# A change to a kernel

A Trainium2 kernel in raw Bass. Each change is traced through the code before it is run; then its result is given, and at the end why.

## The inputs

From the reference program:

~~~python
kernel_name = 'mk_gnn_preln_d1_gnn_r8_87a6ae'
_drawn_inputs = setup_inputs
def setup_inputs(seed: int=0):
    np.random.seed(seed)
    _w = jnp.asarray
    def _rec_inputs():
        import jax
        import jax.numpy as jnp
        _gk = jax.random.key(seed)
        x = -0.0005121 + 1.001 * jax.random.normal(jax.random.fold_in(_gk, 1), (6250, 64), jnp.float32)
        src = jax.random.randint(jax.random.fold_in(_gk, 2), (200000,), 0, 6250, jnp.int32)
        dst = jax.random.randint(jax.random.fold_in(_gk, 3), (200000,), 0, 6250, jnp.int32)
        _o = jnp.argsort(dst, stable=True)
        src = src[_o]
        dst = dst[_o]
        edge_attr_64 = -7.08334e-05 + 0.999895 * jax.random.normal(jax.random.fold_in(_gk, 11), (200000, 64), jnp.float32)
        return (x, src, dst, edge_attr_64)
    x, src, dst, edge_attr_64 = _rec_inputs()
    def _L0_gnn_setup():
        import jax, jax.numpy as jnp
        import numpy as np
        N_BONDS = 6250
        N_EDGES = 75000
        BOND_DIM = 64
        SPH_DIM = 64
        UNITS = 64
        key = jax.random.key(seed)
        k1, k2, k3, k4, k5 = jax.random.split(key, 5)
        bond_features = jax.random.normal(k1, (N_BONDS, BOND_DIM), dtype=jnp.float32)
        edges_sph_features = jax.random.normal(k2, (N_EDGES, SPH_DIM), dtype=jnp.float32)
        seg = jnp.sort(jax.random.randint(k3, (N_EDGES,), 0, N_BONDS, dtype=jnp.int32))
        nbr = jax.random.randint(k4, (N_EDGES,), 0, N_BONDS, dtype=jnp.int32)
        edges_neighbor = jnp.stack([seg, nbr], axis=1)
        kernel = jax.random.normal(k5, (BOND_DIM + SPH_DIM, UNITS), dtype=jnp.float32) * 0.05
        bias = jnp.zeros((UNITS,), dtype=jnp.float32)
        return {'bond_features': bond_features, 'edges_sph_features': edges_sph_features, 'edges_neighbor': edges_neighbor, 'kernel': kernel, 'bias': bias}
    _L0_gnn_all = _L0_gnn_setup()
    _L0_gnn_in = {k: v for k, v in _L0_gnn_all.items() if k in ('kernel', 'bias')}
    del _L0_gnn_all
    return {'x': x, 'src': src, 'dst': dst, 'edge_attr_64': edge_attr_64, 'L0_gnn_kernel': _L0_gnn_in['kernel'], 'L0_gnn_bias': _L0_gnn_in['bias']}
def setup_inputs(seed=0):
    import zlib
    import numpy as np
    out = dict(_drawn_inputs(seed))
    spreads = {'L0_gnn_bias': (0.0, 0.426)}
    factors = {}
    for name, (base, spread) in spreads.items():
        noise = np.random.default_rng([zlib.crc32(name.encode()), seed]).standard_normal(out[name].shape)
        drawn = base * np.exp(spread * noise) if base else spread * noise
        out[name] = jnp.asarray(drawn.astype(out[name].dtype))
    for name, factor in factors.items():
        out[name] = (out[name] * factor).astype(out[name].dtype)
    return out
~~~

## The kernel

This version passes the check below. Parts that the changes do not touch are left out, as marked.

~~~python
import concourse.bass as bass
from concourse import mybir
from contextlib import ExitStack
N_NODES, N_EDGES, F, P = 6250, 200000, 64, 128
BLOCKS = -(-N_NODES // P)
LAST = N_NODES - (P - 1) * BLOCKS
PARTS = ((0, LAST), (LAST, BLOCKS))
WIDE = 112
HW_ROWS = P * BLOCKS
PAIR = 2 * F
PAIRS = -(-BLOCKS // 2)
GROUP = 512 // PAIR
GROUPS = -(-PAIRS // GROUP)
STORE_AT = 5
CHUNK_J = 8
CHUNK = CHUNK_J * P
CHUNKS = N_EDGES // CHUNK
REST = N_EDGES - CHUNKS * CHUNK
REST_P = REST // CHUNK_J
TURNS = (CHUNKS + 1) // 2
SPAN = 63
HML = 3 * F
BUCKETS, NODES = 25, 250
EACH = 3
ROWS = (2 * P + BUCKETS * (EACH - 1)) // EACH
SLOTS = EACH * ROWS
SLOT0 = -P
SIDE = P // 2
QS = CHUNK_J // 2
TWOS = 2 * QS
SENT = 7 * P // 8
EDGE_W = F + 1
PARTS_W = 3 * EDGE_W
ROW_USED = EACH * PARTS_W
ROW_W = ROW_USED + 3
IDS = BUCKETS + 1
NEVER = 1000.0
UNITS = 24
CAP = UNITS * P
ZONE_U = 3
FEWEST = CAP - ZONE_U * P
MOST_IN_TWO = -(-2 * P // EACH)
STRIDE = CAP + (TWOS + 1) * MOST_IN_TWO
REGION0 = TWOS * P
BIN_ROWS = REGION0 + BUCKETS * STRIDE
ZERO_BY = 2
MAGIC = 1.5 * 2.0 ** 23
HALF = NODES // 2
COLS = 2 * P
UNIT_GROUPS = ((0, 8), (8, 16), (16, UNITS))
GROUPS_2 = len(UNIT_GROUPS)
B_PIECES = (0, 30, 58, 80, 92, TURNS)
W_B = (CHUNKS + 1) * BUCKETS * CHUNK_J // 2
W_LN = BLOCKS * F
W_TMP = TWOS * BUCKETS
W_YIN = UNITS * ROW_W // 2
W_HOT = [(u1 - u0) * EACH * COLS // 2 for u0, u1 in UNIT_GROUPS]
W_TAB = (CHUNKS + 1) * CHUNK_J
W_ZT = QS * P
W_ROWS = QS * ROW_W // 2
W_SPAN = QS * P // 2
W_HW3 = BLOCKS * HML // 2
W_ALL = max(2 * W_YIN + sum(W_HOT), W_B + W_LN + 6 * W_TMP)
W_PICK = CHUNK_J * SLOTS // 2
W_PARTS = 3 * CHUNK_J * EDGE_W
TABLES = 2 * QS
def gnn_kernel(nc, x, src, dst, attr, kern, bias, out):
    fp32, bf16, i32 = mybir.dt.float32, mybir.dt.bfloat16, mybir.dt.int32
    ALU, ACT, AX = mybir.AluOpType, mybir.ActivationFunctionType, mybir.AxisListType
# ... lines 70 to 75 left out
    with ctx:
        def sb(name, shape, dt):
            return ctx.enter_context(nc.sbuf_tensor(name, shape, dt))
        def sem(name):
            return ctx.enter_context(nc.semaphore(name))
# ... lines 81 to 94 left out
        before = sb("before", [P, P], bf16)
# ... lines 96 to 149 left out
        in_parts = [turn_parts[:, b * W_PARTS:(b + 1) * W_PARTS] for b in range(2)]
        parts = [t.rearrange("p (m j w) -> p m j w", m=3, j=CHUNK_J) for t in in_parts]
        upper = [t.bitcast(bf16).rearrange("p (m j w d) -> p m j w d", m=3, j=CHUNK_J, d=2)[:, :, :, :, 1]
                 for t in in_parts]
        tables = turn_parts[0:TURNS, 0:2 * TABLES * P].rearrange("g (n i) -> g n i", i=P)
# ... lines 155 to 170 left out
            "p (n m d) -> p n m d", m=COLS, d=2) for g in range(GROUPS_2)]
        keys = [sb(f"keys{b}", [P, UNITS // 2, EACH, 2], bf16) for b in range(2)]
        in_run = shared[:, hot_at:hot_at + (CHUNKS + 1) * CHUNK_J].rearrange("p (c j) -> p c j", j=CHUNK_J)
        f_same = shared[:, 0:CHUNK].rearrange("p (j e) -> p j e", e=P)
        f_earlier = shared[:, CHUNK:2 * CHUNK].rearrange("p (j e) -> p j e", e=P)
        f_turned = shared[0:F, 2 * CHUNK:3 * CHUNK].rearrange("p (j e) -> p j e", e=P)
        f_at = 3 * CHUNK
        f_attr, f_hw, f_y = (shared[:, f_at + i * CHUNK_J * F:f_at + (i + 1) * CHUNK_J * F].rearrange(
            "p (j f) -> p j f", f=F) for i in range(3))
        f_at += 3 * CHUNK_J * F
        f_hw3 = shared[:, f_at:f_at + CHUNK_J * HML // 2].bitcast(bf16).rearrange("p (j m) -> p j m", m=HML)
        f_at += CHUNK_J * HML // 2
        f_src, f_move, f_dup = (shared[:, f_at + i * CHUNK_J:f_at + (i + 1) * CHUNK_J] for i in range(3))
        f_to_dst, f_to_src = (shared[:, f_at + (3 + i) * CHUNK_J:f_at + (4 + i) * CHUNK_J].bitcast(i32)
                              for i in range(2))
        ps = ctx.enter_context(nc.psum_tensor("ps", [P, 8, 512], fp32))
        def turned_place(i):
            return ps[:, 2 * i:2 * i + 2, :].rearrange("p a (b c) -> p (a b) c", c=P)
        ps_base = ps[:, 2, 0:2 * TURNS].rearrange("p (g t) -> p g t", g=2)
        ps_count = ps[0:TURNS, 3, 0:TWOS * BUCKETS]
        ps_before = ps[0:TURNS, 2, 256:256 + BUCKETS]
        ps_total = ps[0:1, 2, 320:320 + BUCKETS]
        ps_cover = ps[0:1, 2, 384:385]
        ps_dest = ps[:, 2, 400:400 + QS]
        ps_rank = ps[:, 3, 0:BUCKETS * CHUNK_J].rearrange("p (b j) -> p b j", j=CHUNK_J)
        ps_rows = [ps[:, 4 * i:4 * i + 2, :].rearrange("p a (k c) -> p (a k) c", k=2) for i in range(2)]
        ps_t = ps[:, 6, :].rearrange("p (q e) -> p q e", e=P)
        ps_y = ps[:, 7, :].rearrange("p (q e) -> p q e", e=P)
        ps_bound = ps[:, 0:2, 0:4 * TURNS].rearrange("p a (n t) -> p a n t", t=TURNS)
        ps_step = ps[:, 6:8, 0:4 * TURNS].rearrange("p a (n t) -> p a n t", t=TURNS)
        ps_sum = [ps[:, 2 * b:2 * b + 2, 0:HML] for b in range(2)]
        bins = nc.dram_tensor("bins", [BIN_ROWS, ROW_W], bf16, kind="Internal").ap()
        hw_dram = nc.dram_tensor("hw_dram", [HW_ROWS, HML], bf16, kind="Internal").ap()
        rel_dram = nc.dram_tensor("rel_dram", [TURNS, 2, 2, QS * P], bf16, kind="Internal").ap()
        acc = nc.dram_tensor("acc", [N_NODES + P, F], fp32, kind="Internal").ap()
        rest_clear = sem("rest_clear")
        w_clear = sem("w_clear")
        consts = sem("consts")
        pads_clear = sem("pads_clear")
        nodes_known = sem("nodes_known")
        rows_known = sem("rows_known")
        zero_ready = sem("zero_ready")
        zeroed = sem("zeroed")
        src_in = sem("src_in")
        dst_in = sem("dst_in")
        x_in = [sem(f"x_in{i}") for i in range(2)]
        w_in = sem("w_in")
# ... lines 218 to 246 left out
        bounds_kept = sem("bounds_kept")
        steps_kept = sem("steps_kept")
        ln_centred = sem("ln_centred")
        ln_squared = sem("ln_squared")
        ln_var_ready = sem("ln_var_ready")
        ln_std = sem("ln_std")
        h_ready = sem("h_ready")
        ht_ready = sem("ht_ready")
        ht_kept = sem("ht_kept")
        hw_ready = sem("hw_ready")
        hw_kept = sem("hw_kept")
        hw_stored = sem("hw_stored")
        xb_in = sem("xb_in")
        z_landed = [sem(f"z_landed{b}") for b in range(2)]
        rel_landed = [sem(f"rel_landed{b}") for b in range(2)]
        w_landed = [sem(f"w_landed{b}") for b in range(2)]
        t_ready = sem("t_ready")
        t_kept = sem("t_kept")
        span_ready = sem("span_ready")
        y_ready = sem("y_ready")
        y_kept = sem("y_kept")
        key_ready = sem("key_ready")
        rest_ready = sem("rest_ready")
        low_ready = sem("low_ready")
        rank_ready = sem("rank_ready")
        hits_ready = sem("hits_ready")
        place_ready = sem("place_ready")
        pick_ready = sem("pick_ready")
        near_ready = sem("near_ready")
        dest_ready = sem("dest_ready")
        row_ready = sem("row_ready")
        packed = sem("packed")
        row_kept = sem("row_kept")
        added = [[sem(f"added{b}_{q}") for q in range(QS)] for b in range(2)]
        yin_landed = [[sem(f"yin_landed{b}_{g}") for g in range(GROUPS_2)] for b in range(2)]
        keys_ready = sem("keys_ready")
        n_hot_ready = sem("n_hot_ready")
        group_done = sem("group_done")
        sum_step = sem("sum_step")
        out_ready = sem("out_ready")
        stored = sem("stored")
        covered = sem("covered")
        cover_total = sem("cover_total")
        bad_ready = sem("bad_ready")
        f_x = sem("f_x")
        f_biased = sem("f_biased")
        f_begun = sem("f_begun")
# ... lines 294 to 313 left out
        F_ALL = 16 * CHUNK_J
# ... lines 315 to 320 left out
        def rows_of(t, part):
            b0, b1 = part
            most = t[0:(P - 1) * BLOCKS, :].rearrange("(p b) f -> p b f", b=BLOCKS)[:, b0:b1, :]
            if b0 >= LAST:
                return most, None
            return most, t[(P - 1) * BLOCKS + b0:N_NODES, :].rearrange("(p b) f -> p b f", p=1)
        def until(eng, semaphore, value):
            if not isinstance(value, int) or value > 0:
                eng.wait_ge(semaphore, value)
        def chunks(eng, body, after_first=None):
            for turn in range(2):
                body(turn, 0, P, turn % 2)
                body(turn, 1, P, turn % 2)
                if turn == 0 and after_first:
                    after_first()
            with eng.Fori(1, TURNS // 2 - 1) as two:
                for odd in range(2):
                    body(2 * two + odd, 0, P, odd)
                    body(2 * two + odd, 1, P, odd)
            body(TURNS - 2, 0, P, 0)
            body(TURNS - 2, 1, P, 0)
            body(TURNS - 1, 0, P, 1)
            body(TURNS - 1, 1, REST_P, 1)
        def with_next(turn, b, odd, step):
            if b == 0:
                step(turn, 1, odd)
            elif not (isinstance(turn, int) and turn == TURNS - 1):
                step(turn + 1, 0, 1 - odd)
        def with_second(turn, b, odd, step):
            if not (isinstance(turn, int) and turn == TURNS - 1):
                step(turn + 1, b, 1 - odd)
        def buckets(eng, body):
            body(0, 0, 0)
            with eng.Fori(0, BUCKETS // 2) as r:
                body(2 * r + 1, 1, r)
                body(2 * r + 2, 0, r + 1)
        def further(eng, before, body, after=None):
            eng.wait_ge(bad_ready, 1)
            unfit = eng.value_load(bad[0:1, 0:1], min_val=0, max_val=1)
            with eng.If(unfit > 0):
                if before:
                    before()
                body(0, P)
                with eng.Fori(1, CHUNKS) as c:
                    body(c, P)
                body(CHUNKS, REST_P)
                if after:
                    after()
        block = ctx.enter_context(nc.Block())
        @block.sync
        def _(sp):
# ... lines 372 to 381 left out
            def load_attr(turn, b, n):
                c = turn * 2 + b
                until(sp, t_ready, c - 1)
                piece = attr_rest if n == REST_P else attr_c[c, :, :, :]
                sp.dma_start(attr_in[b][0:n, :, :], piece).then_inc(z_landed[b], 16)
            def load_rel(turn, b):
                until(sp, span_ready, turn * 2 + b - 1)
                for h in range(2):
                    sp.dma_start(rel_in[b][h * SIDE:(h + 1) * SIDE, :],
                                 rel_dram[bass.ds(turn, 1), b, h, :].broadcast_to([SIDE, QS * P])
                                 ).then_inc(rel_landed[b], 16)
            def load_run(turn, b):
                c = turn * 2 + b
                base = sp.value_load(base_row[0:1, bass.ds(c, 1)], min_val=0, max_val=N_NODES - SPAN)
                until(sp, y_ready, c - 1)
                for h in range(2):
                    sp.dma_start(run_in[b][h * SIDE:h * SIDE + SPAN, h, :], hw_dram[bass.ds(base, SPAN), :]
                                 ).then_inc(w_landed[b], 16)
            def load(turn, b, n):
                load_attr(turn, b, n)
                load_rel(turn, b)
                load_run(turn, b)
# ... lines 404 to 441 left out
            def load_bucket(i, b, r):
                at = i * STRIDE + REGION0
                rows = bins[bass.ds(at, CAP), :].rearrange("(p u) c -> p u c", u=UNITS)
                for g, (u0, u1) in enumerate(UNIT_GROUPS):
                    until(sp, group_done, GROUPS_2 * (i - 2) + g + 1)
                    sp.dma_start(yin[b][:, u0:u1, :], rows[:, u0:u1, :]).then_inc(yin_landed[b][g], 16)
            def store_bucket(i):
                sp.wait_ge(out_ready, i + 1)
                rows = out_by_bucket[bass.ds(i, 1), :, :].rearrange("i p c -> (i p) c")
                piece = xb_rows[:, bass.ds(i, 1), :].rearrange("p i c -> p (i c)")
                sp.dma_start(rows[0:WIDE, :], piece[0:WIDE, :]).then_inc(stored, 16)
                sp.dma_start(rows[WIDE:HALF, :], piece[WIDE:HALF, :]).then_inc(stored, 16)
# ... lines 454 to 464 left out
            def begin():
                for p0, p1 in ((0, WIDE), (WIDE, HALF)):
                    sp.dma_start(xb_rows[p0:p1, :, :], x_by_bucket[p0:p1, :, :]).then_inc(f_x, 16)
                sp.wait_ge(f_biased, 1)
                sp.dma_start(acc[0:N_NODES, :].rearrange("(i p h) f -> p i (h f)", p=HALF, h=2),
                             xb_rows).then_inc(f_begun, 16)
            def load_further(c, n):
                until(sp, f_added, F_ALL * c)
                piece = attr_rest if n == REST_P else attr_c[bass.ds(c, 1), :, :, :].rearrange("c p j f -> (c p) j f")
                sp.dma_start(f_attr[0:n, :, :], piece).then_inc(f_landed, 16)
            def give():
                sp.wait_ge(f_added, F_ALL * (CHUNKS + 1))
                sp.dma_start(out, acc[0:N_NODES, :]).then_inc(f_copied, 16)
                sp.wait_ge(f_copied, 16)
            further(sp, begin, load_further, give)
        @block.gpsimd
        def _(pool):
# ... lines 482 to 531 left out
            for g in range(2):
                nc.gpsimd.tensor_tensor(
                    rel_t[:, g, :].rearrange("t (h q p) -> t h q p", h=2, q=QS),
                    chunk_f[0:TURNS, 1, g, :].rearrange("t (p q h) -> t h q p", q=QS, h=2),
                    base_f[0:TURNS, g:g + 1].unsqueeze(2).unsqueeze(3).broadcast_to([TURNS, 2, QS, P]),
                    ALU.subtract).then_inc(rel_ready, 1)
            pool.wait_ge(hw_rest, 2)
            nc.gpsimd.memset(s_bound, NEVER).then_inc(tables_clear, 1)
# ... lines 540 to 544 left out
            for b in range(2):
                nc.gpsimd.memset(parts[b][:, 1:3, :, F:EDGE_W], 0.0).then_inc(pads_clear, 1)
            def scatter(turn, b, n, odd):
                c = turn * 2 + b
                pool.wait_ge(row_ready, c + 1)
                for q in range(QS):
                    pool.wait_ge(row_kept, QS * c + q + 1)
                    until(pool, added[b][q], 16 * turn)
                    pool.nop(nofuse=True)
                    nc.gpsimd.indirect_dma_start(
                        out=bins[:, :],
                        out_offset=bass.IndirectOffsetOnAxis(ap=to_row[odd][b][0:SENT, q:q + 1], axis=0),
                        in_=row_out[b][q][0:SENT, :], in_offset=None).then_inc(added[b][q], 16)
            chunks(pool, scatter)
            def add_further(c, n):
# ... lines 560 to 569 left out
                for j in range(CHUNK_J):
                    until(pool, f_added, F_ALL * c + 16 * j)
                    pool.nop(nofuse=True)
                    nc.gpsimd.indirect_dma_start(
# ... lines 574 to 577 left out
        def _(act):
# ... lines 579 to 588 left out
            act.wait_ge(src_in, 64)
            nc.scalar.copy(chunk_f[0:TURNS, 0, 0, :], src_chunk[0:TURNS, 0, :]).then_inc(src_ready[0], 1)
            for i, (b0, b1) in enumerate(PARTS):
                act.wait_ge(ln_centred, i + 1)
                nc.scalar.square(ln_sq[:, b0:b1, :], ln[:, b0:b1, :]).then_inc(ln_squared, 1)
            turned_to = [tab.rearrange("p (t g) j -> p g j t", g=2) for tab in (tab_src[:, :, :], tab_rel[:, :, :])]
            for i in range(4):
                act.wait_ge(turned, i + 1)
                nc.scalar.copy(turned_to[i // 2][:, i % 2, :, :], turned_place(i)[:, :, 0:TURNS]
                               ).then_inc(turned_kept, 1)
            for i, (b0, b1) in enumerate(PARTS):
                act.wait_ge(ln_var_ready, i + 1)
                nc.scalar.sqrt(ln_rstd[:, b0:b1], ln_var[:, b0:b1]).then_inc(ln_std, 1)
            def keep_hw(g):
                b0, b1 = g * GROUP * 2, min((g + 1) * GROUP * 2, BLOCKS)
                act.wait_ge(hw_ready, g + 1)
                nc.scalar.copy(hw[:, b0:b1, :].rearrange("p b f -> p (b f)"),
                               ps[:, 6 + g % 2, 0:(b1 - b0) * F]).then_inc(hw_kept, 1)
            for g in range(GROUPS):
                n = min(GROUP, PAIRS - g * GROUP)
                rows = PAIR if g < GROUPS - 1 else F
                act.wait_ge(ht_ready, g + 1)
                nc.scalar.copy(ht[0:rows, g * GROUP:g * GROUP + n, :].rearrange("p t c -> p (t c)"),
                               ps[0:rows, g % 2, 0:n * P]).then_inc(ht_kept, 1)
                if g > 0:
                    keep_hw(g - 1)
# ... lines 615 to 618 left out
            for b0, b1 in ((0, at), (at, BLOCKS)):
                nc.scalar.copy(hw3[:, b0:b1, 0:F], hw[:, b0:b1, :]).then_inc(hw_high, 1)
            for i, (b0, b1) in enumerate(((0, at), (at, BLOCKS))):
                act.wait_ge(hw_rest, i + 1)
                nc.scalar.copy(hw3[:, b0:b1, F:2 * F], ln[:, b0:b1, :]).then_inc(hw_mid, 1)
            act.wait_ge(first_known, 2)
            act.wait_ge(tables_clear, 2)
            for part in range(2):
                nc.scalar.copy(s_bound[:, :, part * SIDE:part * SIDE + IDS], first_row[:, :, :]).then_inc(bounds_laid, 1)
            act.wait_ge(steps_turned, 1)
            nc.scalar.copy(t_step[:, :, :].rearrange("p t (a n) -> p a n t", a=2), ps_step).then_inc(steps_kept, 1)
            def keep_t(turn, b, odd):
                c = turn * 2 + b
                act.wait_ge(t_ready, c + 1)
                until(act, y_ready, c - 1)
                nc.scalar.copy(zt[b], ps_t).then_inc(t_kept, 1)
            def keep_y(turn, b, odd):
                c = turn * 2 + b
                act.wait_ge(y_ready, c + 1)
                until(act, packed, QS * (c - 1))
                nc.scalar.copy(parts[b][:, 0, :, 0:F], ps_y.rearrange("p q (h f) -> p (q h) f", h=2)).then_inc(y_kept, 1)
                nc.scalar.copy(parts[b][:, 0, :, F:EDGE_W],
                               tab_key[:, bass.ds(c, 1), :].rearrange("p c (j a) -> p (c j) a", a=1)
                               ).then_inc(key_ready, 1)
            def keep(turn, b, n, odd):
                c = turn * 2 + b
                with_next(turn, b, odd, keep_y)
                with_second(turn, b, odd, keep_t)
                for q in range(QS):
                    act.wait_ge(packed, QS * c + q + 1)
                    until(act, added[b][q], 16 * turn)
                    if isinstance(c, int) and c == 0 and q == 0:
                        act.wait_ge(pads_clear, 1)
                    nc.scalar.copy(row_out[b][q][0:ROWS, 0:ROW_USED].rearrange("p (k w) -> p k w", w=PARTS_W),
                                   ps_rows[q % 2][0:ROWS, 0:EACH, 0:PARTS_W]).then_inc(row_kept, 1)
            act.wait_ge(hw_stored, 32)
            keep_t(0, 0, 0)
            keep_t(0, 1, 0)
            keep_y(0, 0, 0)
            chunks(act, keep)
            def take_keys(i, b, r):
                for g, (u0, u1) in enumerate(UNIT_GROUPS):
                    act.wait_ge(yin_landed[b][g], 16 * (r + 1))
                    until(act, n_hot_ready, GROUPS_2 * (i - 1) + 1)
                    nc.scalar.copy(keys[b][:, u0 // 2:u1 // 2, :, :],
                                   yin[b][:, u0:u1, 0:ROW_USED].rearrange("p (r d) (k w) -> p r k d w", d=2, w=PARTS_W
                                                                          )[:, :, :, :, F]).then_inc(keys_ready, 1)
            buckets(act, take_keys)
            def keep_further(c, n):
                act.wait_ge(f_turned_ready, c + 1)
                nc.scalar.copy(f_turned[:, :, 0:n], turned_place(2)[0:F, :, 0:n]).then_inc(f_turned_kept, 1)
                act.wait_ge(f_summed, c + 1)
                nc.scalar.copy(f_y[0:n, :, :], ps[0:n, 7, :].rearrange("p (j f) -> p j f", f=F)).then_inc(f_kept, 1)
            further(act, None, keep_further)
        @block.vector
        def _(vec):
            links = [0]
            def link(ins):
                links[0] += 1
                ins.then_inc(dve, 1)
                vec.wait_ge(dve, links[0])
            nc.vector.memset(cover[:, :], 0.0)
            for i, (b0, b1) in enumerate(PARTS):
# ... lines 682 to 685 left out
            for b0, b1 in PARTS:
                nc.vector.tensor_tensor(ln[:, b0:b1, :], xres[:, b0:b1, :],
                                        ln_m[:, b0:b1].unsqueeze(2).broadcast_to([P, b1 - b0, F]),
                                        ALU.subtract).then_inc(ln_centred, 1)
            vec.wait_ge(src_in, 64)
            nc.vector.tensor_copy(chunk_f[0:TURNS, 0, 1, :], src_chunk[0:TURNS, 1, :]).then_inc(src_ready[1], 1)
# ... lines 692 to 731 left out
            link(nc.vector.tensor_tensor(tab_rel[:, :, :], tab_rel[:, :, :],
                                         base_b[:, :].unsqueeze(2).broadcast_to([P, CHUNKS + 1, CHUNK_J]),
                                         ALU.subtract))
            at = STORE_AT * GROUP * 2
            for i, (b0, b1) in enumerate(((0, at), (at, BLOCKS))):
                vec.wait_ge(hw_high, i + 1)
                nc.vector.tensor_tensor(ln[:, b0:b1, :], hw[:, b0:b1, :], hw3[:, b0:b1, 0:F],
                                        ALU.subtract).then_inc(hw_rest, 1)
            for i, (b0, b1) in enumerate(((0, at), (at, BLOCKS))):
                vec.wait_ge(hw_mid, i + 1)
                nc.vector.tensor_tensor(hw3[:, b0:b1, 2 * F:HML], ln[:, b0:b1, :], hw3[:, b0:b1, F:2 * F],
                                        ALU.subtract).then_inc(hw_low, 1)
            vec.wait_ge(counts_ready, 1)
            link(nc.vector.tensor_scalar(counted, ps_count, 1.0, 1.0 / EACH, ALU.add, ALU.mult))
# ... lines 746 to 758 left out
            first = first_row[:, :, 0:BUCKETS]
            nc.vector.tensor_tensor(rows2, sums2, rows2, ALU.subtract)
            nc.vector.tensor_tensor(first, sums1, rows1, ALU.subtract).then_inc(first_known, 1)
            nc.vector.tensor_copy(first_row[:, :, BUCKETS:IDS], sums1[:, :, BUCKETS - 1:BUCKETS]).then_inc(first_known, 1)
            vec.wait_ge(first_known, 1)
# ... lines 764 to 776 left out
            link(nc.vector.tensor_tensor(to_dest[:, :, 0:BUCKETS], rows2.rearrange("g b t -> g t b"), first,
                                         ALU.subtract))
            step_f = shared[0:TURNS, W_B + W_LN + 3 * W_TMP:W_B + W_LN + 3 * W_TMP + TWOS * IDS].rearrange(
                "g (t i) -> g t i", i=IDS)
            nc.vector.tensor_copy(step_f[:, :, 0:1], to_dest[:, :, 0:1])
            link(nc.vector.tensor_tensor(step_f[:, :, 1:IDS], to_dest[:, :, 1:IDS], to_dest[:, :, 0:BUCKETS],
                                         ALU.subtract))
            link(nc.vector.tensor_copy(step_high[:, :, :], step_f))
            vec.wait_ge(tables_clear, 2)
            nc.vector.tensor_copy(s_step[:, :, 0:IDS], step_high[:, :, :]).then_inc(steps_laid, 1)
            nc.vector.tensor_tensor(s_step[:, :, SIDE:SIDE + IDS], step_f, step_high[:, :, :], ALU.subtract
                                    ).then_inc(steps_laid, 1)
            link(nc.vector.tensor_scalar(fit[:, 0:BUCKETS], ps_total, float(FEWEST), float(CAP), ALU.max, ALU.min))
            link(nc.vector.tensor_tensor(fit[:, 0:BUCKETS], fit[:, 0:BUCKETS], ps_total, ALU.is_equal))
            nc.vector.tensor_reduce(fit[:, BUCKETS:BUCKETS + 1], fit[:, 0:BUCKETS], AX.X, ALU.add)
            def spread(turn, b, odd):
                c = turn * 2 + b
                vec.wait_ge(rel_landed[b], 32 * (turn + 1))
                until(vec, y_ready, c - 1)
                nc.vector.tensor_scalar(span_t[b], rel_in[b], span_no[:, 0:1], None, ALU.is_equal).then_inc(span_ready, 1)
            def compare_rows(turn, b, odd):
                c = turn * 2 + b
                until(vec, dest_ready, c - 1)
                bound = t_bound[:, bass.ds(turn, 1), b * QS:(b + 1) * QS].rearrange("p t (a d) -> p (t a) d", d=2)
                nc.vector.tensor_tensor(near[b][:, :, :, :], bound.unsqueeze(2).broadcast_to([P, QS // 2, ROWS, 2]),
                                        iota_row[:, :, :].unsqueeze(1).broadcast_to([P, QS // 2, ROWS, 2]),
                                        ALU.is_le).then_inc(near_ready, 1)
            def prepare(turn, b, odd):
                c = turn * 2 + b
                vec.wait_ge(rank_ready, c + 1)
                nc.vector.tensor_tensor(hits[:, :, :], ps_rank,
                                        hot[:, bass.ds(c, 1), :, :].rearrange("p c b j -> p (c b) j"),
                                        ALU.mult).then_inc(hits_ready, 1)
                vec.wait_ge(y_kept, c + 1)
                nc.vector.tensor_tensor(parts[b][:, 1, :, 0:F], parts[b][:, 0, :, 0:F], upper[b][:, 0, :, 0:F],
                                        ALU.subtract).then_inc(rest_ready, 1)
                vec.wait_ge(hits_ready, c + 1)
                with nc.allow_low_precision(reason="whole numbers under 256"):
                    nc.vector.tensor_reduce(place[:, :, :, :].rearrange("p h a d -> p (a d) h"),
                                            hits[:, :, :].rearrange("p b (x h) -> p x h b", h=2), AX.X, ALU.add
                                            ).then_inc(place_ready, 1)
                vec.wait_ge(rest_ready, c + 1)
                nc.vector.tensor_tensor(parts[b][:, 2, :, 0:F], parts[b][:, 1, :, 0:F], upper[b][:, 1, :, 0:F],
                                        ALU.subtract).then_inc(low_ready, 1)
                vec.wait_ge(place_ready, c + 1)
                until(vec, packed, QS * (c - 1))
                if isinstance(c, int) and c == 0:
                    vec.wait_ge(zeroed, 16 * BUCKETS)
                    vec.wait_ge(src_used, 1)
                for h in range(2):
                    for a in range(QS // 2):
                        nc.vector.tensor_tensor(pick[b][:, h * 2 + a, :, :], iota_slot[:, :, :],
                                                place[:, h, a, :].unsqueeze(1).broadcast_to([P, SLOTS, 2]),
                                                ALU.is_equal).then_inc(pick_ready, 1)
                vec.wait_ge(dest_ready, c + 1)
                for q in range(QS):
                    until(vec, added[b][q], 16 * (turn - 1))
                nc.vector.tensor_scalar(to_row[odd][b][0:ROWS, :], ps_dest[0:ROWS, :], row_no[0:ROWS, 0:1],
                                        None, ALU.add).then_inc(row_ready, 1)
            def prepare_later(turn, b, n, odd):
                with_second(turn, b, odd, spread)
                with_next(turn, b, odd, prepare)
                with_second(turn, b, odd, compare_rows)
            def add_bias():
                vec.wait_ge(bias_in, 16)
                vec.wait_ge(xb_in, 32)
                link(nc.vector.tensor_tensor(xb.rearrange("p i h f -> p (i h) f"), xb.rearrange("p i h f -> p (i h) f"),
                                             bias_b[0:HALF, :].unsqueeze(1).broadcast_to([HALF, 2 * BUCKETS, F]),
                                             ALU.add))
            vec.wait_ge(consts, 3)
            vec.wait_ge(bounds_turned, 1)
            nc.vector.tensor_copy(t_bound[:, :, :].rearrange("p t (a n) -> p a n t", a=2), ps_bound).then_inc(bounds_kept, 1)
            vec.wait_ge(rows_known, 1)
            vec.wait_ge(bounds_kept, 1)
            compare_rows(0, 0, 0)
            spread(0, 0, 0)
            spread(0, 1, 0)
            prepare(0, 0, 0)
# ... lines 855 to 867 left out
            def finish(i, b):
                vec.wait_ge(group_done, GROUPS_2 * i + GROUPS_2)
                piece = xb[:, bass.ds(i, 1), :, :].rearrange("p i h f -> p (i h) f")
                for s in range(3):
                    last = nc.vector.tensor_tensor(piece, piece, ps_sum[b][0:HALF, :, s * F:(s + 1) * F], ALU.add)
                    if s < 2:
                        last.then_inc(sum_step, 1)
                        vec.wait_ge(sum_step, 2 * i + s + 1)
                last.then_inc(out_ready, 1)
            def hot_bucket(i, b, r):
                for g, (u0, u1) in enumerate(UNIT_GROUPS):
                    many = (u1 - u0) // 2 * EACH
                    vec.wait_ge(keys_ready, GROUPS_2 * i + g + 1)
                    until(vec, group_done, GROUPS_2 * (i - 1) + g + 1)
                    nc.vector.tensor_tensor(node_hot[g],
                                            iota_node[:, :, :].unsqueeze(1).broadcast_to([P, many, COLS, 2]),
# ... lines 884 to 892 left out
            def begin():
                vec.wait_ge(f_x, 32)
                nc.vector.tensor_tensor(xb.rearrange("p i h f -> p (i h) f"), xb.rearrange("p i h f -> p (i h) f"),
                                        bias_b[0:HALF, :].unsqueeze(1).broadcast_to([HALF, 2 * BUCKETS, F]),
                                        ALU.add).then_inc(f_biased, 1)
            def compare_further(c, n):
                until(vec, f_added, F_ALL * c)
                at = bass.ds(c, 1)
                nc.vector.scalar_tensor_tensor(f_src, tab_bucket[:, at, :].rearrange("p c j -> p (c j)"), float(NODES),
# ... lines 902 to 932 left out
                nc.vector.tensor_tensor(f_hw[0:n, :, :], f_hw[0:n, :, :],
                                        ps[0:n, 6, :].rearrange("p (j f) -> p j f", f=F), ALU.add
                                        ).then_inc(f_y_ready, 1)
            further(vec, begin, compare_further)
        @block.tensor
        def _(pe):
# ... lines 939 to 957 left out
            def count(i):
                pe.wait_ge(hot_ready, i + 1)
                for t in range(B_PIECES[i], B_PIECES[i + 1]):
                    for h in range(2):
                        last = nc.tensor.matmul(ps_count.rearrange("g (x q) -> g x q", q=QS),
                                                slide[:, TURNS - 1 - t:2 * TURNS - 1 - t],
                                                hot[:, 2 * t:2 * t + 2, :, :].rearrange("p c b (q h) -> p (c b) q h", h=2
                                                                                        )[:, :, :, h],
                                                start=t == 0 and h == 0, stop=t == TURNS - 1 and h == 1)
                return last
            def turn_h(g):
                until(pe, ht_kept, g - 1)
                for t in range(g * GROUP, min((g + 1) * GROUP, PAIRS)):
                    if t in (0, LAST // 2):
                        pe.wait_ge(h_ready, 1 if t == 0 else 2)
                    pair = ln[:, 2 * t:min(2 * t + 2, BLOCKS), :].rearrange("p b f -> p (b f)")
                    last = nc.tensor.transpose(ps[0:pair.shape[1], g % 2, (t - g * GROUP) * P:][:, 0:P], pair,
                                               ident[:, :])
                last.then_inc(ht_ready, 1)
            def multiply_h(g):
                pe.wait_ge(ht_kept, g + 1)
                if g == 0:
                    pe.wait_ge(w_in, 64)
                    pe.wait_ge(turned_kept, 4)
                until(pe, hw_kept, g - 1)
                for t in range(g * GROUP, min((g + 1) * GROUP, PAIRS)):
                    k = t - g * GROUP
                    n = PAIR if 2 * t + 2 <= BLOCKS else F
                    last = nc.tensor.matmul(ps[:, 6 + g % 2, k * PAIR:k * PAIR + n], ht[0:n, t, :], w_h2[0:n, 0:n],
                                            start=True, stop=True)
                last.then_inc(hw_ready, 1)
            count(0)
            count(1)
            for g in range(GROUPS + 1):
                if g < GROUPS:
                    turn_h(g)
                if g > 0:
                    multiply_h(g - 1)
            count(2)
            count(3)
            count(4).then_inc(counts_ready, 1)
            pe.wait_ge(sums_ready, 1)
            nc.tensor.matmul(ps_before, sooner_f[:, :], sums2[:, :, TWOS - 1], start=True, stop=True)
            nc.tensor.matmul(ps_total, ones[0:TURNS, :], sums2[:, :, TWOS - 1], start=True, stop=True
                             ).then_inc(before_ready, 1)
            pe.wait_ge(first_ready, 2)
            pe.wait_ge(hw_kept, GROUPS)
            def rank(turn, b, odd):
                c = turn * 2 + b
                until(pe, hits_ready, c)
                pe.nop(nofuse=True)
                nc.tensor.matmul(ps_rank, sooner[:, :], hot[:, bass.ds(c, 1), :, :].rearrange("p c b j -> p (c b) j"),
                                 start=True, stop=False)
                by_pair = hot[:, bass.ds(c, 1), :, :].rearrange("p c b (q h) -> p (c b) q h", h=2)
                nc.tensor.matmul(ps_rank.rearrange("p b (q h) -> p b q h", h=2)[:, :, :, 1], ones_b[:, :],
                                 by_pair[:, :, :, 0], start=False, stop=False)
                nc.tensor.matmul(ps_rank, ident_b[0:TURNS, bass.ds(turn, 1)].broadcast_to([TURNS, P]),
                                 first3[:, b, :, :], start=False, stop=True).then_inc(rank_ready, 1)
            def find_rows(turn, b, odd):
                c = turn * 2 + b
                pe.wait_ge(near_ready, c + 1)
                until(pe, row_ready, c)
                if isinstance(c, int) and c == 0:
                    pe.wait_ge(steps_kept, 1)
                pe.nop(nofuse=True)
                for q in range(QS):
                    last = nc.tensor.matmul(ps_dest[0:ROWS, q:q + 1], near[b][:, q // 2, :, q % 2],
                                            t_step[:, bass.ds(turn, 1), b * QS + q:b * QS + q + 1].rearrange(
                                                "p t i -> p (t i)"), start=True, stop=True)
                last.then_inc(dest_ready, 1)
            def turn_attr(turn, b, odd):
                c = turn * 2 + b
                pe.wait_ge(z_landed[b], 16 * (turn + 1))
                until(pe, t_kept, c)
                if isinstance(c, int) and c == 0:
                    pe.wait_ge(steps_kept, 1)
                pe.nop(nofuse=True)
                for q in range(QS):
                    last = nc.tensor.transpose(ps_t[:, q, :], attr_in[b][:, 2 * q:2 * q + 2, :].rearrange("p j f -> p (j f)"),
                                               ident[:, :])
                last.then_inc(t_ready, 1)
            def multiply(turn, b, q):
                c = turn * 2 + b
                if q == 0:
                    pe.wait_ge(t_kept, c + 1)
                    pe.wait_ge(span_ready, c + 1)
                    pe.wait_ge(w_landed[b], 32 * (turn + 1))
                    until(pe, y_kept, c)
                    pe.nop(nofuse=True)
                at = ps_y[:, q, :].rearrange("p (h f) -> p h f", h=2)
                nc.tensor.matmul(ps_y[:, q, :], zt[b][:, q, :], w_attr[:, :], start=True, stop=False)
                for m in range(3):
                    last = nc.tensor.matmul(at, span_t[b][:, q * P:(q + 1) * P], run_in[b][:, :, m * F:(m + 1) * F],
                                            start=False, stop=m == 2)
                if q == QS - 1:
                    last.then_inc(y_ready, 1)
            def pack(turn, b, n, q):
                c = turn * 2 + b
                if q == 0:
                    pe.wait_ge(low_ready, c + 1)
                    pe.wait_ge(key_ready, c + 1)
                    pe.wait_ge(pick_ready, QS * (c + 1))
                    if isinstance(c, int) and c == 0:
                        pe.wait_ge(pads_clear, 3)
                        pe.wait_ge(bounds_kept, 1)
                until(pe, row_kept, QS * c + q - 1)
                pe.nop(nofuse=True)
                for k in range(EACH):
                    for h in range(2):
                        last = nc.tensor.matmul(ps_rows[q % 2][0:ROWS, k, 0:PARTS_W],
                                                pick[b][0:n, h * 2 + q // 2, k * ROWS:(k + 1) * ROWS, q % 2],
                                                upper[b][0:n, :, 2 * q + h, :], start=h == 0, stop=h == 1)
                last.then_inc(packed, 1)
            def chunk(turn, b, n, odd):
                with_second(turn, b, odd, turn_attr)
                with_next(turn, b, odd, rank)
                with_next(turn, b, odd, find_rows)
                for q in range(QS):
                    pack(turn, b, n, q)
                    if q > 0:
                        with_second(turn, b, odd, lambda t, c, o: multiply(t, c, q - 1))
                with_second(turn, b, odd, lambda t, c, o: multiply(t, c, QS - 1))
            rank(0, 0, 0)
            pe.wait_ge(bounds_laid, 2)
            for n in range(TABLES):
                last = nc.tensor.transpose(ps_bound[:, n // 4, n % 4, :], s_bound[:, n, :], ident[0:TURNS, 0:TURNS])
            last.then_inc(bounds_turned, 1)
            pe.wait_ge(steps_laid, 2)
            for n in range(TABLES):
                last = nc.tensor.transpose(ps_step[:, n // 4, n % 4, :], s_step[:, n, :], ident[0:TURNS, 0:TURNS])
            last.then_inc(steps_turned, 1)
            turn_attr(0, 0, 0)
            pe.wait_ge(w_in, 64)
            turn_attr(0, 1, 0)
            for b in range(2):
                for q in range(QS):
                    multiply(0, b, q)
            find_rows(0, 0, 0)
            chunks(pe, chunk)
            pe.wait_ge(covered, 1)
            nc.tensor.matmul(ps_cover, cover[:, 2:3], ones[:, :], start=True, stop=True).then_inc(cover_total, 1)
            pe.wait_ge(bad_ready, 1)
            def sum_bucket(i, b, r):
                until(pe, out_ready, i - 1)
                for g, (u0, u1) in enumerate(UNIT_GROUPS):
                    pe.wait_ge(n_hot_ready, GROUPS_2 * i + g + 1)
                    pe.nop(nofuse=True)
                    for u in range(u0, u1):
                        for k in range(EACH):
                            rows = yin[b][:, u, k * PARTS_W:(k + 1) * PARTS_W].rearrange("p (m w) -> p m w", w=EDGE_W)
                            for h in range(2):
                                last = nc.tensor.matmul(
                                    ps_sum[b][:, h, :], node_hot[g][:, (u - u0) // 2 * EACH + k, h * P:(h + 1) * P, u % 2],
                                    rows[:, :, 0:F], start=u == 0 and k == 0, stop=u == UNITS - 1 and k == EACH - 1)
                    last.then_inc(group_done, 1)
            buckets(pe, sum_bucket)
            def multiply_further(c, n):
                pe.wait_ge(f_src_ready, c + 1)
                pe.nop(nofuse=True)
                for j in range(CHUNK_J):
                    last = nc.tensor.matmul(turned_place(0)[0:n, j, 0:n], f_src[0:n, j:j + 1].broadcast_to([n, n]),
# ... lines 1119 to 1127 left out
                for j in range(CHUNK_J):
                    last = nc.tensor.matmul(ps[0:n, 6, j * F:(j + 1) * F], f_turned[:, j, 0:n], w_attr[0:F, 0:F],
                                            start=True, stop=True)
                last.then_inc(f_product, 1)
# ... lines 1132 to 1134 left out
                for j in range(CHUNK_J):
                    last = nc.tensor.matmul(ps[0:n, 7, j * F:(j + 1) * F], f_same[0:n, j, 0:n], f_hw[0:n, j, :],
                                            start=True, stop=True)
                last.then_inc(f_summed, 1)
            further(pe, None, multiply_further)
def kernel(**inputs):
# ... lines 1141 to 1147 left out
    for name in names:
        a = _np.ascontiguousarray(inputs[name])
        arrays[f"in_{name}_dram"] = a
        args.append(nc.dram_tensor(f"in_{name}_dram", a.shape, _mybir.dt.from_np(a.dtype), kind="ExternalInput").ap())
    out = nc.dram_tensor("out_dram", (N_NODES, F), _mybir.dt.float32, kind="ExternalOutput").ap()
# ... lines 1153 to 1156 left out
~~~

## The check

Each version is built for the chip and then run in the instruction-level simulator with its race detector on. The run must end, and the outputs must be finite and agree with the reference within bounds. A version can fail by a data race, a semaphore race, a deadlock, NaN or inf, wrong values, a read of memory that it has not written, or a refusal by the build. The simulator fills memory that was never written with NaN and refuses most reads of bytes that still belong to an earlier tile.

## Change 1, to the kernel above

~~~diff
--- before.py
+++ after.py
@@ -191,7 +191,8 @@
         ps_before = ps[0:TURNS, 2, 256:256 + BUCKETS]
         ps_total = ps[0:1, 2, 320:320 + BUCKETS]
         ps_cover = ps[0:1, 2, 384:385]
-        ps_dest = ps[:, 2, 400:400 + QS]
+        ps_dest = ps[:, 3, 400:400 + QS]
+        ps_rest = ps[:, 2, :].rearrange("p (j f) -> p j f", f=F)
         ps_rank = ps[:, 3, 0:BUCKETS * CHUNK_J].rearrange("p (b j) -> p b j", j=CHUNK_J)
         ps_rows = [ps[:, 4 * i:4 * i + 2, :].rearrange("p a (k c) -> p (a k) c", k=2) for i in range(2)]
         ps_t = ps[:, 6, :].rearrange("p (q e) -> p q e", e=P)
@@ -267,6 +268,7 @@
         y_kept = sem("y_kept")
         key_ready = sem("key_ready")
         rest_ready = sem("rest_ready")
+        rest_kept = sem("rest_kept")
         low_ready = sem("low_ready")
         rank_ready = sem("rank_ready")
         hits_ready = sem("hits_ready")
@@ -640,10 +642,15 @@
                 nc.scalar.copy(parts[b][:, 0, :, F:EDGE_W],
                                tab_key[:, bass.ds(c, 1), :].rearrange("p c (j a) -> p (c j) a", a=1)
                                ).then_inc(key_ready, 1)
+            def keep_rest(turn, b, odd):
+                c = turn * 2 + b
+                act.wait_ge(rest_ready, c + 1)
+                nc.scalar.copy(parts[b][:, 1, :, 0:F], ps_rest).then_inc(rest_kept, 1)
             def keep(turn, b, n, odd):
                 c = turn * 2 + b
                 with_next(turn, b, odd, keep_y)
                 with_second(turn, b, odd, keep_t)
+                with_next(turn, b, odd, keep_rest)
                 for q in range(QS):
                     act.wait_ge(packed, QS * c + q + 1)
                     until(act, added[b][q], 16 * turn)
@@ -655,6 +662,7 @@
             keep_t(0, 0, 0)
             keep_t(0, 1, 0)
             keep_y(0, 0, 0)
+            keep_rest(0, 0, 0)
             chunks(act, keep)
             def take_keys(i, b, r):
                 for g, (u0, u1) in enumerate(UNIT_GROUPS):
@@ -808,16 +816,15 @@
                                         hot[:, bass.ds(c, 1), :, :].rearrange("p c b j -> p (c b) j"),
                                         ALU.mult).then_inc(hits_ready, 1)
                 vec.wait_ge(y_kept, c + 1)
-                nc.vector.tensor_tensor(parts[b][:, 1, :, 0:F], parts[b][:, 0, :, 0:F], upper[b][:, 0, :, 0:F],
+                until(vec, rest_kept, c)
+                until(vec, low_ready, c)
+                nc.vector.tensor_tensor(ps_rest, ps_y.rearrange("p q (h f) -> p (q h) f", h=2), upper[b][:, 0, :, 0:F],
                                         ALU.subtract).then_inc(rest_ready, 1)
                 vec.wait_ge(hits_ready, c + 1)
                 with nc.allow_low_precision(reason="whole numbers under 256"):
                     nc.vector.tensor_reduce(place[:, :, :, :].rearrange("p h a d -> p (a d) h"),
                                             hits[:, :, :].rearrange("p b (x h) -> p x h b", h=2), AX.X, ALU.add
                                             ).then_inc(place_ready, 1)
-                vec.wait_ge(rest_ready, c + 1)
-                nc.vector.tensor_tensor(parts[b][:, 2, :, 0:F], parts[b][:, 1, :, 0:F], upper[b][:, 1, :, 0:F],
-                                        ALU.subtract).then_inc(low_ready, 1)
                 vec.wait_ge(place_ready, c + 1)
                 until(vec, packed, QS * (c - 1))
                 if isinstance(c, int) and c == 0:
@@ -828,6 +835,9 @@
                         nc.vector.tensor_tensor(pick[b][:, h * 2 + a, :, :], iota_slot[:, :, :],
                                                 place[:, h, a, :].unsqueeze(1).broadcast_to([P, SLOTS, 2]),
                                                 ALU.is_equal).then_inc(pick_ready, 1)
+                vec.wait_ge(rest_kept, c + 1)
+                nc.vector.tensor_tensor(parts[b][:, 2, :, 0:F], ps_rest, upper[b][:, 1, :, 0:F],
+                                        ALU.subtract).then_inc(low_ready, 1)
                 vec.wait_ge(dest_ready, c + 1)
                 for q in range(QS):
                     until(vec, added[b][q], 16 * (turn - 1))
@@ -1042,7 +1052,7 @@
                     pe.wait_ge(t_kept, c + 1)
                     pe.wait_ge(span_ready, c + 1)
                     pe.wait_ge(w_landed[b], 32 * (turn + 1))
-                    until(pe, y_kept, c)
+                    until(pe, rest_ready, c)
                     pe.nop(nofuse=True)
                 at = ps_y[:, q, :].rearrange("p (h f) -> p h f", h=2)
                 nc.tensor.matmul(ps_y[:, q, :], zt[b][:, q, :], w_attr[:, :], start=True, stop=False)
~~~

### Trace

1. Hunks in order.
 - PSUM views: `ps_dest` moves from bank 2 to bank 3, columns 400:404. New `ps_rest` is all 512 columns of bank 2, as [128, 8, 64].
 - Semaphores: `rest_kept` is added.
 - Scalar engine: `keep_rest` copies `ps_rest` to `parts[b][:, 1, :, 0:F]`. It is called once before `chunks` and then inside `keep`, after `keep_t`.
 - Vector engine, first remainder: it reads `ps_y` and writes `ps_rest`, with added waits on `rest_kept` and `low_ready`.
 - Vector engine, second remainder: it moves behind the picks, waits `rest_kept >= c + 1` and reads `ps_rest`.
 - Tensor engine: `multiply` waits `rest_ready >= c` instead of `y_kept >= c`.

2. Operands. `ps_rest` is fp32, 8*64 = 512 columns, exactly one 2 KiB bank. The first subtraction takes `ps_y` (PSUM) and `upper` (SBUF). The second takes `ps_rest` and `upper`. Each has one PSUM tensor input, which the Trainium skill's page on PSUM allows, and the PSUM output is 4-byte. All shapes are [128, 8, 64]. Legal.

3. Is `parts[b][:, 1]` overwritten while an earlier pack reads it? For chunk c, `keep_y` waits `packed >= QS * (c - 1)`, so pack of c-2 (same b) is complete. `keep_rest(c)` follows it on the strict-FIFO scalar queue. For the vector write to part 2, `until(vec, packed, QS * (c - 1))` stands before the picks, and the write now comes after them. Both close.

4. Does the pack see all three parts? `low_ready >= c + 1` comes from an instruction behind `rest_kept >= c + 1`, so part 1 has landed; `key_ready` follows `y_kept` for part 0. Pads keep their own waits. Closed.

5. Is `ps_y` reused too early? `multiply(c)` waits `rest_ready >= c`, that is the remainder of c-1. That remainder waited `y_kept >= c`, so both readers of `ps_y` are finished. Closed.

6. Is `ps_rest` reused too early? Remainder c waits `rest_kept >= c` (scalar read of c-1) and `low_ready >= c` (vector read of c-1). At c = 0 both are skipped. Earlier tenants of bank 2 are `ps_base`, `ps_before` and `ps_total`. `ps_total` is read by vector instructions with `link`. The tensor engine wrote these before `rank(0)` in its program order, and remainder 0 waits `rank_ready >= 1`. `ps_cover` is written after `covered`, once the chunks are done. The readers of `ps_base` and `ps_before` are in omitted lines. Nothing printed opens a hole here.

7. Deadlock at the start. The tensor engine runs `rank(0)`, tables, `turn_attr(0,0)`, `turn_attr(0,1)`, `multiply` for chunk 0, then `multiply` for chunk 1, which waits `rest_ready >= 1`. The vector engine reaches remainder 0 after `rank_ready >= 1` and `y_kept >= 1`, from `keep_y(0)` after both `keep_t` calls. Then `multiply(1)` goes on, `find_rows(0)` follows, and the vector engine needs `dest_ready` only at the end of `prepare(0)`. `keep_rest(0)` needs only `rest_ready >= 1`. No cycle.

8. Deadlock in the middle, chunk body c = 10. Tensor: `turn_attr(12)` (`t_kept >= 12`), `rank(11)` (`hits_ready >= 11`), `find_rows(11)`, pack(10). Scalar: `keep_y(11)`, `keep_t(12)` (`t_ready >= 13`, `y_ready >= 11`), `keep_rest(11)` (`rest_ready >= 12`), rows of 10. Vector: `spread(12)`, `prepare(11)`. Remainder 11 needs `rank_ready >= 12`, issued before pack(10), so `keep_rest(11)` proceeds and `row_kept` moves, freeing pack q = 2. `multiply(12)` wants `rest_ready >= 12`, also delivered. No cycle. At the last chunk `with_next` skips `keep_rest`, `rank` and `prepare` alike, so the counts match.

9. Now bank 3. `ps_rank` holds 25*8 = 200 columns, 0:200; `ps_dest` is 400:404. The bytes are disjoint, but it is one bank, and `ps_dest[0:ROWS]` with ROWS = (256+50)//3 = 102 touches all four quadrants. Do the accumulate bits suffer? `rank` is a three-matmul group that ends before `find_rows` issues. The matmuls run in order, and each of the four `find_rows` matmuls is a complete `start=True, stop=True` group. Values survive.

10. Can two engines be in bank 3 at once? Take body c = 10. The tensor engine issues `rank(11)`, which raises `rank_ready` to 12. The vector engine then starts `tensor_tensor(hits, ps_rank, ...)`, a read of bank 3. The tensor engine goes straight to `find_rows(11)`, which waits `near_ready >= 12` and `row_ready >= 11`. `near_ready` reached 12 in `compare_rows(11)`, during the previous body. `row_ready` reached 11 at the end of `prepare(10)`, before `prepare(11)` began. Neither wait involves `hits_ready >= 12`. So the four matmuls write `ps_dest` in bank 3 while the vector engine reads `ps_rank` there, with nothing ordering them.

11. The other direction: `prepare(10)` reads `ps_dest` for `to_row` at its end. The next bank-3 writer is `rank(11)`, which waits only `hits_ready >= 11`, raised near the start of `prepare(10)`. Its other predecessors are `multiply(11)` in body 9, needing `rest_ready >= 11`, and `turn_attr(12)`, needing `t_kept >= 12`. Neither reaches `row_ready >= 11`. So `rank(11)` may write bank 3 during the `to_row` read. At the start it is the same: after `find_rows(0)` raises `dest_ready`, `rank(1)` waits only `hits_ready >= 1`, while `to_row` for chunk 0 is still being read.

12. Does disjointness of columns excuse this? The Trainium skill's page on PSUM says it does not: a tensor-engine write and a vector read of one bank and quadrant at the same time raise `PSUM_COLLISION`, even at disjoint columns, and the guard must be by bank. Before the change `ps_dest` lay in bank 2, where `rank` and the `hits` read never went, so the missing waits did not matter.

13. Forecast. The remainder path through bank 2 is well ordered and no wait cycle appears. Values would be right if the accesses never collided. The fault is the shared bank 3: `find_rows` against the `hits` read in every steady body, and `rank` against the `to_row` read from the first chunk. The race detector should report a PSUM bank conflict first.

Verdict before the run: it fails with a data race (chance of passing: 9 in 100).

### Result

The version failed with a data race.

~~~text
PsumBankConflict: PSUM bank conflict (core 0): DVE READ(ps) and the earlier PE WRITE(ps) both use PSUM bank 3, partitions 0-31, and nothing orders them: the earlier instruction is PE instruction #352 and engine DVE is only synchronized with PE instructions through #345.
Prior Instruction I-2843 :  PE Matmult out=[dt.float32@ps_set+1536:[[4096, 128], [1, 200]]] in=[dt.bfloat16@first3_set+200:[[400, 98], [1, 200]], dt.bfloat16@ident_b_set:[[128, 98], [0, 128]]] start_tensor_calc=False stop_tensor_calc=True tile_size=(128, 128) tile_position=(0, 0)  update:S[rank_ready]++1
Current Instruction I-1799 : DVE TensorScalarPtr wait:S[dest_ready]>=1 out=[dt.int32@to_row0_0_set:[[4, 102], [1, 4]]] in=[dt.float32@ps_set+1936:[[4096, 102], [1, 4]], dt.float32@row_no_set:[[2, 102], [1, 1]]] op0=AluOpType.add reverse0=False op1=AluOpType.bypass reverse1=False apply_transpose=False is_tensor_scalar_addr=False is_scalar_tensor_tensor=False is_tensor_tensor_scan=False negate_second_output=False  update:S[row_ready]++1
~~~

## Trying a fix

Step 11: PE #352 is `rank(1)` writing bank 3 (`first3_set+200`), while I-1799 is chunk 0's `to_row` read at `ps_set+1936`; DVE knows PE only through #345. `rank` needs `row_ready >= c`; for step 10's opposite overlap, `find_rows` needs `hits_ready >= c + 1`.

~~~diff
--- before.py
+++ after.py
@@ -1016,4 +1016,5 @@
                 c = turn * 2 + b
                 until(pe, hits_ready, c)
+                until(pe, row_ready, c)
                 pe.nop(nofuse=True)
                 nc.tensor.matmul(ps_rank, sooner[:, :], hot[:, bass.ds(c, 1), :, :].rearrange("p c b j -> p (c b) j"),
@@ -1027,4 +1028,5 @@
                 c = turn * 2 + b
                 pe.wait_ge(near_ready, c + 1)
+                pe.wait_ge(hits_ready, c + 1)
                 until(pe, row_ready, c)
                 if isinstance(c, int) and c == 0:
~~~

Bank 3 then alternates strictly: `rank(c)`, the `hits` read, `find_rows(c)`, the `to_row` read, `rank(c + 1)`. The new risk is a wait cycle. `find_rows` already waited `row_ready >= c`, and that count does not need `rank(c)`; `hits` needs only `rank_ready >= c + 1` and loads already under way. Likely no cycle, then. The remaining doubt is a conflict in bank 2 with a reader in left-out lines. Chance of passing: 87 in 100.

The patched version passed the check.

The pass confirms the two waits together; neither was tried alone, and nothing was run on a chip. They cure the fault, giving up the overlap of `find_rows` with the `hits` read and of `rank` with the `to_row` read. The forecast's "`hits` needs only `rank_ready >= c + 1`" and loads is false: `spread` for chunk c + 1 stands ahead and waits `y_ready >= c`, already raised. That the loads were already under way rests partly on left-out lines.

## Why change 1 failed

The deciding rule comes from the Trainium skill's page on PSUM: accesses by two engines must be ordered by bank and quadrant, not by address. Overlap on a chip raises `PSUM_COLLISION` and can give the reader wrong data, so the harm is real when the timing overlaps. In the passing kernel, `ps_dest` in bank 2 kept each of these reads in a different bank from the write that could overtake it.

The trace in hindsight. The forecast was right, and step 11 decided it. Step 10 found a second unordered pair, `find_rows` against the `hits` read; the message does not show it, and the patched version orders it with `hits_ready >= c + 1`. Step 11's list of what precedes `rank(11)` leaves out `find_rows(10)` and `pack(9)`; their waits do not reach `row_ready >= 11` either.

Step 6's list of earlier tenants of bank 2 is incomplete: `turned_place(1)` covers banks 2 and 3, and the scalar engine copies from it. The omission does no harm, because `multiply_h(0)` waits `turned_kept >= 4` before `rank(0)` in the tensor engine's order, and remainder 0 waits on `rank(0)`. Step 6 also left the readers of `ps_base` and `ps_before` to omitted lines; the patched version keeps `ps_rest` in bank 2, and the check raises nothing there.

The two added waits bring no deadlock, and the prologue keeps its order: `find_rows(0, 0, 0)` stays behind chunk 1's `multiply`, whose `rest_ready >= 1` already comes after the first `hits` read in the vector engine's order.

To carry over. When a PSUM view moves to another bank, list every reader and writer of all views in the new bank and check that each cross-engine pair that shares a 32-partition quadrant is ordered, whatever columns they use. When a wait is added or moved earlier to get that order, recheck the prologue and the steady body for a cycle.
